# Two-layer transformer block: cross-attention, self-attention, routed and grouped expert feed-forwards

A Trainium2 kernel in Tile, and a series of changes to it. Each change is traced through the code, then its result is given.

The kernel keeps the residual `X` for 2048 tokens in SBUF as sixteen slices of 128 tokens and works through eight batches of two slices each. In the first layer, `together` interleaves generators so that the scores of one unit, the values of the unit before it and the preparation of a batch for later units are issued side by side; a unit's `finish` adds its result to `X` one unit later. Tokens are then ranked per expert on VectorE and TensorE, scattered to `xs` in DRAM by indirect DMA, run through fifteen expert tiles and gathered back from `ys`. The second layer runs cross-attention again, chooses one token of each group of 32 for each of 128 sub-experts, and applies the grouped feed-forward through `PT`, `inner` and `RT`. Dependencies between instructions on a tile are tracked in program order and become semaphore waits, or queue order only between two TensorE instructions, and the `bufs` of each pool or tile limits how many tiles of one tag live at once.

## The inputs

The reference program's inputs, by name, type and shape:

~~~text
x: float32 [8, 256, 256]
ctx_1024: float32 [8, 120, 256]
condB_tau: float32 [8]
fside_BxS2_0: float32 [8, 120]
L0_xcond_Wq: float32 [256, 256]
L0_xcond_bq: float32 [256]
L0_xcond_Wk: float32 [256, 256]
L0_xcond_bk: float32 [256]
L0_xcond_Wv: float32 [256, 256]
L0_xcond_bv: float32 [256]
L0_xcond_Wo: float32 [256, 256]
L0_xcond_bo: float32 [256]
L0_ffn_ln1_g: float32 [256]
L0_ffn_ln1_b: float32 [256]
L0_ffn_ln2_g: float32 [256]
L0_ffn_ln2_b: float32 [256]
L0_ffn_wq: float32 [256, 256]
L0_ffn_bq: float32 [256]
L0_ffn_wk: float32 [256, 256]
L0_ffn_bk: float32 [256]
L0_ffn_wv: float32 [256, 256]
L0_ffn_bv: float32 [256]
L0_ffn_wo: float32 [256, 256]
L0_ffn_bo: float32 [256]
L0_ffn_gate_w: float32 [256, 8]
L0_ffn_gate_b: float32 [8]
L0_ffn_w1: float32 [8, 256, 1024]
L0_ffn_b1: float32 [8, 1024]
L0_ffn_w2: float32 [8, 1024, 256]
L0_ffn_b2: float32 [8, 256]
L1_xcond_Wq: float32 [256, 256]
L1_xcond_bq: float32 [256]
L1_xcond_Wk: float32 [256, 256]
L1_xcond_bk: float32 [256]
L1_xcond_Wv: float32 [256, 256]
L1_xcond_bv: float32 [256]
L1_xcond_Wo: float32 [256, 256]
L1_xcond_bo: float32 [256]
L1_ffn_Wc: float32 [256, 32, 4]
L1_ffn_bc: float32 [32, 4]
L1_ffn_W1: float32 [32, 4, 256, 32]
L1_ffn_b1: float32 [32, 4, 32]
L1_ffn_W2: float32 [32, 4, 256, 32]
L1_ffn_b2: float32 [32, 4, 256]
~~~

## The kernel

This version passes the check below.

~~~python
from contextlib import ExitStack
import numpy as np
import concourse.bass as bass
import concourse.tile as tile
from concourse import mybir
from concourse._compat import with_exitstack
F32 = mybir.dt.float32
I32 = mybir.dt.int32
AF = mybir.ActivationFunctionType
ALU = mybir.AluOpType
AX = mybir.AxisListType
PSUM = bass.MemoryType.PSUM
DRAM = bass.MemoryType.DRAM
P = 128
B, S, D, H, DK = 8, 256, 256, 16, 16
SK = 120
NT = B * S
NTT = NT // P
E, F = 8, 1024
NF = F // P
TM = 256
NMT = NT // TM + E - 1
NE, NS, ES, G = 32, 4, 32, 32
NES = NE * NS
NG = NT // G
EPS = 1e-5
ISQ = 0.25
COLS = ["L0_xcond_bq", "L0_xcond_bk", "L0_ffn_bq", "L0_ffn_bk", "L0_ffn_ln1_g", "L0_ffn_ln1_b",
        "L0_ffn_ln2_g", "L0_ffn_ln2_b", "L1_xcond_bq", "L1_xcond_bk", "L1_ffn_bc"]
ROWS = ["L0_xcond_bv", "L0_xcond_bo", "L0_ffn_bv", "L0_ffn_bo", "L1_xcond_bv", "L1_xcond_bo",
        "L0_ffn_gate_b", "condB_tau", "fside_BxS2_0"]
ROW_N = [D, D, D, D, D, D, E, B, B * SK]
CONSTS = {"ident": P, "before": P, "ones": P, "hmask": 8, "gmask": 4, "eminus": E, "part": 1,
          "tie": G, "thresh": NT // TM, "tiles": NMT, "nhalf": 2}
W1N = 2 * F + NF
def together(*tasks):
    live = [[0.0, 1.0 / n, g] for g, n in tasks]
    while live:
        nxt = min(live, key=lambda x: x[0])
        nxt[0] += nxt[1]
        if next(nxt[2], StopIteration) is StopIteration:
            live.remove(nxt)
def constants():
    p = np.arange(P)[:, None]
    full = lambda row: np.broadcast_to(np.asarray(row, np.float32)[None, :], (P, len(row)))
    parts = {
        "ident": np.eye(P),
        "before": p < np.arange(P)[None, :],
        "ones": np.ones((P, P)),
        "hmask": p // DK == np.arange(8)[None, :],
        "gmask": p // G == np.arange(4)[None, :],
        "eminus": full(np.arange(E) - E),
        "part": p,
        "tie": full(np.linspace(0.0, 1e-6, G)),
        "thresh": full(np.arange(NT // TM) * TM),
        "tiles": full(np.arange(NMT)),
        "nhalf": np.full((P, 2), -0.5),
    }
    return np.concatenate([np.asarray(parts[k], np.float32) for k in CONSTS], axis=1)
@with_exitstack
def block_kernel(ctx: ExitStack, tc: tile.TileContext, a: dict, out: bass.AP):
    nc = tc.nc
    V, A, T, GP = nc.vector, nc.scalar, nc.tensor, nc.gpsimd
    const = ctx.enter_context(tc.tile_pool(name="const", bufs=1))
    state = ctx.enter_context(tc.tile_pool(name="state", bufs=1))
    small = ctx.enter_context(tc.tile_pool(name="small", bufs=4))
    dram = ctx.enter_context(tc.tile_pool(name="scratch", bufs=1, space=DRAM))
    cst = const.tile([P, sum(CONSTS.values())], F32, name="cst")
    nc.sync.dma_start(out=cst, in_=a["cst"])
    k, at = {}, 0
    for name, n in CONSTS.items():
        k[name] = cst[:, at:at + n]
        at += n
    ident = k["ident"]
    col = const.tile([P, a["cols"].shape[1]], F32, name="col")
    nc.sync.dma_start(out=col, in_=a["cols"])
    cols, at = {}, 0
    for name in COLS:
        n = 1 if name == "L1_ffn_bc" else 2
        cols[name] = col[:, at:at + n]
        at += n
    row = const.tile([P, sum(ROW_N)], F32, name="row")
    nc.scalar.dma_start(out=row, in_=a["rows"].partition_broadcast(P))
    rows, at = {}, 0
    for name, n in zip(ROWS, ROW_N):
        rows[name] = row[:, at:at + n]
        at += n
    tau = rows["condB_tau"]
    ctxT = const.tile([P, 2, B * SK], F32, name="ctxT")
    nc.scalar.dma_start(out=ctxT, in_=a["ctxT"].rearrange("(c p) t -> p c t", p=P))
    delta = rows["fside_BxS2_0"]
    V.tensor_scalar_mul(delta, delta, ISQ)
    def load_w(pool, name, n=D, eng=None):
        t = pool.tile([P, 2, n], F32, name="w_" + name)
        (eng or nc.sync).dma_start(out=t, in_=a[name].rearrange("(c p) n -> p c n", p=P))
        return t
    X = state.tile([P, NTT, D], F32, name="X")
    for b in range(B):
        nc.sync.dma_start(
            out=X[:, 2 * b:2 * b + 2, :],
            in_=a["x"][b * S:(b + 1) * S, :].rearrange("(i p) d -> p i d", p=P),
        )
    xs = dram.tile([NMT * TM, D], F32, name="xs")
    ys = dram.tile([NMT * TM, D], F32, name="ys")
    def norm(dst, src, n=2):
        stats = small.tile([P, n, 6], F32, name="stats")
        mv = small.tile([P, n, 2], F32, name="mv")
        ve = small.tile([P, n], F32, name="ve")
        rstd = small.tile([P, n], F32, name="rstd")
        for i in range(n):
            V.bn_stats(stats[:, i, :], src[:, i, :])
            V.bn_aggr(mv[:, i, :], stats[:, i, :])
        V.tensor_scalar(ve, mv[:, :, 1], EPS, None, ALU.add)
        GP.tensor_tensor(rstd, ve, k["nhalf"][:, :n], ALU.pow)
        for i in range(n):
            V.tensor_scalar(
                dst[:, i, :], src[:, i, :], mv[:, i, 0:1], rstd[:, i:i + 1],
                ALU.subtract, ALU.mult,
            )
    def attention_kit(ctx2, ps_bufs=(2, 2, 2)):
        work = ctx2.enter_context(tc.tile_pool(name="work", bufs=2))
        ps_sc = ctx2.enter_context(tc.tile_pool(name="ps_sc", bufs=ps_bufs[0], space=PSUM))
        ps_tr = ctx2.enter_context(tc.tile_pool(name="ps_tr", bufs=ps_bufs[1], space=PSUM))
        ps_mm = ctx2.enter_context(tc.tile_pool(name="ps_mm", bufs=ps_bufs[2], space=PSUM))
        def transposed(src):
            tp = ps_tr.tile([P, 2, 2, P], F32, name="tr")
            for c in range(2):
                for i in range(2):
                    T.transpose(tp[:, c, i, :], src[:, i, c * P:(c + 1) * P], ident)
            return tp.rearrange("p c i t -> p c (i t)")
        def project_T(dst, w, xT, bias, scale=None):
            pq = ps_mm.tile([P, 2, S], F32, name="mm")
            for m in range(2):
                for c in range(2):
                    T.matmul(pq[:, m, :], w[:, c, m * P:(m + 1) * P], xT[:, c, :],
                             start=c == 0, stop=c == 1)
            for m in range(2):
                if scale is None:
                    V.tensor_scalar(dst[:, m, :], pq[:, m, :], bias[:, m:m + 1], None, ALU.add)
                else:
                    V.tensor_scalar(dst[:, m, :], pq[:, m, :], bias[:, m:m + 1], scale,
                                    ALU.add, ALU.mult)
        def spread(dst, kT, n):
            for m in range(2):
                GP.tensor_tensor(
                    dst[m],
                    kT[:, m, :].unsqueeze(1).to_broadcast([P, 8, n]),
                    k["hmask"].unsqueeze(2).to_broadcast([P, 8, n]),
                    ALU.mult,
                )
        def keys(b, w):
            pk = ps_mm.tile([P, 2, S], F32, name="mm")
            kT = work.tile([P, 2, SK], F32, name="kT")
            for m in range(2):
                for c in range(2):
                    T.matmul(pk[:, m, :SK], w["k"][:, c, m * P:(m + 1) * P],
                             ctxT[:, c, b * SK:(b + 1) * SK], start=c == 0, stop=c == 1)
            for m in range(2):
                A.activation(kT[:, m, :], pk[:, m, :SK], AF.Identity, bias=w["bk"][:, m:m + 1])
            return kT
        def cross_prep(u, w, b):
            xn = work.tile([P, 2, D], F32, name="xn")
            norm(xn, X[:, 2 * b:2 * b + 2, :])
            kT = keys(b, w)
            kbd = [work.tile([P, 8, SK], F32, name="kbd", bufs=4) for _ in range(2)]
            spread(kbd, kT, SK)
            yield
            pv = ps_mm.tile([P, 512], F32, name="mm")
            for c in range(2):
                T.matmul(pv[:SK, :D], ctxT[:, c, b * SK:(b + 1) * SK], w["v"][:, c, :],
                         start=c == 0, stop=c == 1)
            v = work.tile([P, D], F32, name="v")
            V.tensor_tensor(v[:SK, :], pv[:SK, :D], w["bv"][:SK, :], ALU.add)
            yield
            tp = transposed(xn)
            xT = work.tile([P, 2, S], F32, name="xT")
            A.copy(xT, tp)
            yield
            qT = work.tile([P, 2, S], F32, name="qT")
            project_T(qT, w["q"], xT, w["bq"], ISQ)
            u.update(q=qT, k=kbd, v=v)
        def cross_scores(u, r, b, t):
            r["sums"] = small.tile([P, H], F32, name="sums")
            r["probs"] = []
            for m in range(2):
                sc = ps_sc.tile([P, 8, P], F32, name="sc")
                for j in range(2):
                    T.matmul(sc[:, 4 * j:4 * j + 4, :SK], u["q"][:, m, t * P:(t + 1) * P],
                             u["k"][m][:, 4 * j:4 * j + 4, :], start=True, stop=True)
                p = work.tile([P, 8, SK], F32, name="p", bufs=4)
                V.scalar_tensor_tensor(
                    p, sc[:, :, :SK], tau[:, b:b + 1],
                    delta[:, b * SK:(b + 1) * SK].unsqueeze(1).to_broadcast([P, 8, SK]),
                    ALU.mult, ALU.add,
                )
                top = small.tile([P, 8], F32, name="top")
                V.tensor_reduce(top, p, AX.X, ALU.max, negate=True)
                for h in range(8):
                    A.activation(p[:, h, :], p[:, h, :], AF.Exp, bias=top[:, h:h + 1],
                                 accum_out=r["sums"][:, 8 * m + h:8 * m + h + 1])
                r["probs"].append(p)
                yield
        def cross_values(u, r):
            po = ps_mm.tile([P, 512], F32, name="mm")
            v, held = u["v"], []
            def weigh():
                g, pT = held.pop(0)
                for i in range(4):
                    h = 4 * g + i
                    T.matmul(po[:, h * DK:(h + 1) * DK], pT[:SK, i, :],
                             v[:SK, h * DK:(h + 1) * DK], start=True, stop=True)
            for g in range(4):
                tp = ps_tr.tile([P, 4, P], F32, name="tr")
                for i in range(4):
                    h = 4 * g + i
                    T.transpose(tp[:SK, i, :], r["probs"][h // 8][:, h % 8, :], ident)
                pT = work.tile([P, 4, P], F32, name="pT", bufs=3)
                V.tensor_copy(pT[:SK], tp[:SK])
                held.append((g, pT))
                if g > 0:
                    weigh()
                yield
            weigh()
            r["po"] = po
        def self_prep(u, w, b):
            xin = work.tile([P, 2, D], F32, name="xin", bufs=2)
            norm(xin, X[:, 2 * b:2 * b + 2, :])
            n1 = work.tile([P, 2, D], F32, name="xn")
            norm(n1, xin)
            yield
            yield
            tp = transposed(n1)
            hT = work.tile([P, 2, S], F32, name="xT")
            for c in range(2):
                V.tensor_scalar(hT[:, c, :], tp[:, c, :], cols["L0_ffn_ln1_g"][:, c:c + 1],
                                cols["L0_ffn_ln1_b"][:, c:c + 1], ALU.mult, ALU.add)
            yield
            kT = work.tile([P, 2, S], F32, name="kTs", bufs=1)
            project_T(kT, w["k"], hT, w["bk"])
            kbd = [work.tile([P, 8, S], F32, name="kbds", bufs=3) for _ in range(2)]
            spread(kbd, kT, S)
            yield
            qT = work.tile([P, 2, S], F32, name="qTs")
            project_T(qT, w["q"], hT, w["bq"], ISQ)
            yield
            pv = ps_mm.tile([P, 2, D], F32, name="mm")
            for i in range(2):
                for c in range(2):
                    T.matmul(pv[:, i, :], hT[:, c, i * P:(i + 1) * P], w["v"][:, c, :],
                             start=c == 0, stop=c == 1)
            v = work.tile([P, 2, D], F32, name="vs")
            V.tensor_tensor(v, pv, w["bv"].unsqueeze(1).to_broadcast([P, 2, D]), ALU.add)
            xm = work.tile([P, 2, D], F32, name="xm")
            u.update(xin=xin, q=qT, k=kbd, v=v, xm=xm)
        def self_scores(u, r, b, t):
            r["sums"] = small.tile([P, H], F32, name="sums")
            r["probs"] = []
            for g in range(4):
                sc = ps_sc.tile([P, 4, S], F32, name="sc")
                m, h0 = g // 2, 4 * (g % 2)
                for j in range(2):
                    T.matmul(sc[:, 2 * j:2 * j + 2, :], u["q"][:, m, t * P:(t + 1) * P],
                             u["k"][m][:, h0 + 2 * j:h0 + 2 * j + 2, :], start=True, stop=True)
                top = small.tile([P, 4], F32, name="tops")
                V.tensor_reduce(top, sc, AX.X, ALU.max, negate=True)
                p = work.tile([P, 4, S], F32, name="ps", bufs=5)
                for h in range(4):
                    A.activation(p[:, h, :], sc[:, h, :], AF.Exp, bias=top[:, h:h + 1],
                                 accum_out=r["sums"][:, 4 * g + h:4 * g + h + 1])
                r["probs"].append(p)
                yield
        def self_values(u, r):
            po = ps_mm.tile([P, 512], F32, name="mm")
            v, held = u["v"], []
            def weigh():
                g, pT = held.pop(0)
                for i in range(4):
                    h, c = 2 * g + i // 2, i % 2
                    T.matmul(po[:, h * DK:(h + 1) * DK], pT[:, i, :],
                             v[:, c, h * DK:(h + 1) * DK], start=c == 0, stop=c == 1)
            for g in range(8):
                tp = ps_tr.tile([P, 4, P], F32, name="tr")
                for i in range(4):
                    h, c = 2 * g + i // 2, i % 2
                    T.transpose(tp[:, i, :], r["probs"][h // 4][:, h % 4, c * P:(c + 1) * P],
                                ident)
                pT = work.tile([P, 4, P], F32, name="pT", bufs=3)
                V.tensor_copy(pT, tp)
                held.append((g, pT))
                if g > 0:
                    weigh()
                yield
            weigh()
            r["po"] = po
        def project_out(r, w):
            rs = small.tile([P, H], F32, name="rs")
            V.reciprocal(rs, r["sums"])
            o = work.tile([P, H, DK], F32, name="o")
            V.tensor_tensor(o, r["po"][:, :D].rearrange("p (h d) -> p h d", h=H),
                            rs.unsqueeze(2).to_broadcast([P, H, DK]), ALU.mult)
            of = o.rearrange("p h d -> p (h d)")
            tp = ps_tr.tile([P, 4, P], F32, name="tr")
            for c in range(2):
                T.transpose(tp[:, c, :], of[:, c * P:(c + 1) * P], ident)
            oT = work.tile([P, 2, P], F32, name="oT")
            A.copy(oT, tp[:, :2, :])
            py = ps_mm.tile([P, 512], F32, name="mm")
            for c in range(2):
                T.matmul(py[:, :D], oT[:, c, :], w["o"][:, c, :], start=c == 0, stop=c == 1)
            y = work.tile([P, D], F32, name="y")
            V.tensor_tensor(y, py[:, :D], w["bo"], ALU.add)
            return y
        class Kit:
            pass
        kit = Kit()
        for f in (transposed, cross_prep, cross_scores, cross_values, self_prep,
                  self_scores, self_values, project_out):
            setattr(kit, f.__name__, f)
        kit.work, kit.ps_mm, kit.ps_tr, kit.ps_sc = work, ps_mm, ps_tr, ps_sc
        return kit
    def weights(pool, pre, tail):
        w = {n: load_w(pool, pre + "W" + n if tail else pre + "w" + n) for n in "qkvo"}
        for n in "qk":
            w["b" + n] = cols[pre + "b" + n]
        for n in "vo":
            w["b" + n] = rows[pre + "b" + n]
        return w
    logits = state.tile([P, NTT, E], F32, name="logits")
    with ExitStack() as ca:
        wpool = ca.enter_context(tc.tile_pool(name="wA", bufs=1))
        w0 = weights(wpool, "L0_xcond_", True)
        wf = weights(wpool, "L0_ffn_", False)
        gate = load_w(wpool, "L0_ffn_gate_w", E)
        zero = wpool.tile([P, D], F32, name="zero")
        GP.memset(zero, 0.0)
        nc.scalar.dma_start(
            out=xs.rearrange("(n p) d -> p n d", p=P),
            in_=zero.unsqueeze(1).to_broadcast([P, NMT * TM // P, D]),
        )
        N2 = wpool.tile([P, NTT, D], F32, name="N2")
        with ExitStack() as cb:
            kit = attention_kit(cb)
            work, ps_mm = kit.work, kit.ps_mm
            def route(b, xm):
                n2 = N2[:, 2 * b:2 * b + 2, :]
                norm(n2, xm)
                yield
                tp = kit.transposed(n2)
                hT = work.tile([P, 2, S], F32, name="xT")
                for c in range(2):
                    V.tensor_scalar(hT[:, c, :], tp[:, c, :], cols["L0_ffn_ln2_g"][:, c:c + 1],
                                    cols["L0_ffn_ln2_b"][:, c:c + 1], ALU.mult, ALU.add)
                yield
                pg = ps_mm.tile([P, 512], F32, name="mm")
                for i in range(2):
                    for c in range(2):
                        T.matmul(pg[:, i * E:(i + 1) * E], hT[:, c, i * P:(i + 1) * P],
                                 gate[:, c, :], start=c == 0, stop=c == 1)
                V.tensor_tensor(
                    logits[:, 2 * b:2 * b + 2, :],
                    pg[:, :2 * E].rearrange("p (i e) -> p i e", i=2),
                    rows["L0_ffn_gate_b"].unsqueeze(1).to_broadcast([P, 2, E]), ALU.add,
                )
            def finish_cross(u, r, b, t):
                x = X[:, 2 * b + t, :]
                GP.tensor_tensor(x, x, kit.project_out(r, w0), ALU.add)
            def finish_self(u, r, b, t):
                y = kit.project_out(r, wf)
                GP.tensor_tensor(u["xm"][:, t, :], u["xin"][:, t, :], y, ALU.add)
                x = X[:, 2 * b + t, :]
                GP.tensor_tensor(x, x, u["xm"][:, t, :], ALU.add)
            uc, us = [{} for _ in range(B)], [{} for _ in range(B)]
            units = []
            for b in range(B + 1):
                for t in range(2):
                    if b < B:
                        units.append(("c", b, t))
                    if b > 0:
                        units.append(("s", b - 1, t))
            together((kit.cross_prep(uc[0], w0, 0), 4))
            last = None
            def values():
                kind, u, r = last[:3]
                return (kit.cross_values(u, r), 5) if kind == "c" else (kit.self_values(u, r), 9)
            def finish():
                (finish_cross if last[0] == "c" else finish_self)(*last[1:])
            for kind, b, t in units:
                r, u = {}, (uc if kind == "c" else us)[b]
                if kind == "s" and t == 0 and b in (0, B - 1):
                    if last[0] == "c":
                        together(values())
                        finish()
                        together((kit.self_prep(u, wf, b), 6))
                    else:
                        together(values(), (kit.self_prep(u, wf, b), 6))
                        finish()
                    last = None
                tasks = [(kit.cross_scores(u, r, b, t), 2) if kind == "c"
                         else (kit.self_scores(u, r, b, t), 4)]
                if last is not None:
                    tasks.append(values())
                if kind == "c" and t == 0 and b > 1:
                    tasks.append((kit.self_prep(us[b - 1], wf, b - 1), 6))
                if kind == "c" and t == 1 and b + 1 < B:
                    tasks.append((kit.cross_prep(uc[b + 1], w0, b + 1), 4))
                if kind == "c" and t == 1 and b > 1:
                    tasks.append((route(b - 2, us[b - 2]["xm"]), 3))
                together(*tasks)
                if last is not None:
                    finish()
                last = (kind, u, r, b, t)
            together(values())
            finish()
            for b in range(B - 2, B):
                together((route(b, us[b]["xm"]), 3))
        slot = state.tile([P, NTT], I32, name="slot")
        wrow = state.tile([P, NMT], I32, name="wrow")
        erow = state.tile([P, NMT], I32, name="erow")
        with tc.tile_pool(name="route", bufs=1) as rp, tc.tile_pool(
            name="ps_r", bufs=1, space=PSUM
        ) as ps_r:
            top = rp.tile([P, NTT], F32, name="r_top")
            V.tensor_reduce(top, logits, AX.X, ALU.max)
            hit = rp.tile([P, NTT, E], F32, name="r_hit")
            V.tensor_tensor(hit, logits, top.unsqueeze(2).to_broadcast([P, NTT, E]), ALU.is_equal)
            em = k["eminus"].unsqueeze(1).to_broadcast([P, NTT, E])
            V.tensor_tensor(hit, hit, em, ALU.mult)
            first = rp.tile([P, NTT], F32, name="r_first")
            V.tensor_reduce(first, hit, AX.X, ALU.min)
            oh = rp.tile([P, NTT, E], F32, name="r_oh")
            V.tensor_tensor(oh, em, first.unsqueeze(2).to_broadcast([P, NTT, E]), ALU.is_equal)
            ohf = oh.rearrange("p j e -> p (j e)")
            rank = ps_r.tile([P, NTT, E], F32, name="rank")
            T.matmul(rank.rearrange("p j e -> p (j e)"), k["before"], ohf, start=True, stop=True)
            cnt = ps_r.tile([P, NTT, E], F32, name="cnt")
            T.matmul(cnt.rearrange("p j e -> p (j e)"), k["ones"], ohf, start=True, stop=True)
            off = rp.tile([P, NTT + 1, E], F32, name="r_off")
            V.memset(off[:, 0, :], 0.0)
            for j in range(NTT):
                V.tensor_tensor(off[:, j + 1, :], off[:, j, :], cnt[:, j, :], ALU.add)
            total = off[:, NTT, :]
            nk = NT // TM
            more = rp.tile([P, E, nk], F32, name="r_more")
            V.tensor_tensor(more, total.unsqueeze(2).to_broadcast([P, E, nk]),
                            k["thresh"].unsqueeze(1).to_broadcast([P, E, nk]), ALU.is_gt)
            ntile = rp.tile([P, E], F32, name="r_ntile")
            V.tensor_reduce(ntile, more, AX.X, ALU.add)
            tend = rp.tile([P, E], F32, name="r_tend")
            V.tensor_copy(tend[:, 0:1], ntile[:, 0:1])
            for e in range(1, E):
                V.tensor_tensor(tend[:, e:e + 1], tend[:, e - 1:e], ntile[:, e:e + 1], ALU.add)
            base = rp.tile([P, E], F32, name="r_base")
            V.tensor_tensor(base, tend, ntile, ALU.subtract)
            V.tensor_scalar_mul(base, base, float(TM))
            where = rp.tile([P, NTT, E], F32, name="r_where")
            V.tensor_tensor(where, rank, off[:, :NTT, :], ALU.add)
            V.tensor_tensor(where, where, base.unsqueeze(1).to_broadcast([P, NTT, E]), ALU.add)
            V.tensor_tensor(where, where, oh, ALU.mult)
            slotf = rp.tile([P, NTT], F32, name="r_slot")
            V.tensor_reduce(slotf, where, AX.X, ALU.add)
            V.tensor_copy(slot, slotf)
            past = rp.tile([P, NMT, E], F32, name="r_past")
            V.tensor_tensor(past, tend.unsqueeze(1).to_broadcast([P, NMT, E]),
                            k["tiles"].unsqueeze(2).to_broadcast([P, NMT, E]), ALU.is_le)
            ex = rp.tile([P, NMT], F32, name="r_ex")
            V.tensor_reduce(ex, past, AX.X, ALU.add)
            V.tensor_scalar(ex, ex, float(E - 1), None, ALU.min)
            V.tensor_copy(erow, ex)
            V.tensor_scalar(ex, ex, float(P), k["part"], ALU.mult, ALU.add)
            V.tensor_copy(wrow, ex)
        for j in range(NTT):
            GP.indirect_dma_start(
                out=xs, out_offset=bass.IndirectOffsetOnAxis(ap=slot[:, j:j + 1], axis=0),
                in_=N2[:, j, :], in_offset=None,
            )
    with ExitStack() as cm:
        wm = cm.enter_context(tc.tile_pool(name="wM", bufs=3))
        mw = cm.enter_context(tc.tile_pool(name="mwork", bufs=2))
        ps_x = cm.enter_context(tc.tile_pool(name="ps_x", bufs=2, space=PSUM))
        ps_h = cm.enter_context(tc.tile_pool(name="ps_h", bufs=3, space=PSUM))
        ps_y = cm.enter_context(tc.tile_pool(name="ps_y", bufs=3, space=PSUM))
        for i in range(NMT):
            w1 = wm.tile([P, W1N], F32, name="w1")
            GP.indirect_dma_start(
                out=w1, out_offset=None, in_=a["w1"],
                in_offset=bass.IndirectOffsetOnAxis(ap=wrow[:, i:i + 1], axis=0),
            )
            w2 = wm.tile([P, NF * D], F32, name="w2")
            GP.indirect_dma_start(
                out=w2, out_offset=None, in_=a["w2"],
                in_offset=bass.IndirectOffsetOnAxis(ap=wrow[:, i:i + 1], axis=0),
            )
            b2 = wm.tile([P, D], F32, name="b2")
            GP.indirect_dma_start(
                out=b2, out_offset=None, in_=a["b2"],
                in_offset=bass.IndirectOffsetOnAxis(ap=erow[:, i:i + 1], axis=0),
            )
            xg = mw.tile([P, 2, D], F32, name="xg", bufs=3)
            nc.sync.dma_start(
                out=xg, in_=xs[i * TM:(i + 1) * TM, :].rearrange("(i p) d -> p i d", p=P))
            tp = ps_x.tile([P, 2, 2, P], F32, name="trm")
            for c in range(2):
                for t in range(2):
                    T.transpose(tp[:, c, t, :], xg[:, t, c * P:(c + 1) * P], ident)
            xT = mw.tile([P, 2, TM], F32, name="xTm")
            for c in range(2):
                V.tensor_scalar(
                    xT[:, c, :], tp[:, c, :, :].rearrange("p i t -> p (i t)"),
                    cols["L0_ffn_ln2_g"][:, c:c + 1], cols["L0_ffn_ln2_b"][:, c:c + 1],
                    ALU.mult, ALU.add)
            mid = mw.tile([P, NF, TM], F32, name="mid")
            for f in range(NF):
                ph = ps_h.tile([P, TM], F32, name="ph")
                for c in range(2):
                    T.matmul(ph, w1[:, c * F + f * P:c * F + (f + 1) * P], xT[:, c, :],
                             start=c == 0, stop=c == 1)
                bias = w1[:, 2 * F + f:2 * F + f + 1]
                if f % 2 == 0:
                    A.activation(mid[:, f, :], ph, AF.Relu, bias=bias)
                else:
                    V.tensor_scalar(mid[:, f, :], ph, bias, 0.0, ALU.add, ALU.max)
            y = mw.tile([P, 2, D], F32, name="ym")
            for t in range(2):
                py = ps_y.tile([P, D], F32, name="pym")
                for f in range(NF):
                    T.matmul(py, mid[:, f, t * P:(t + 1) * P], w2[:, f * D:(f + 1) * D],
                             start=f == 0, stop=f == NF - 1)
                V.tensor_tensor(y[:, t, :], py, b2, ALU.add)
            nc.sync.dma_start(
                out=ys[i * TM:(i + 1) * TM, :].rearrange("(i p) d -> p i d", p=P), in_=y)
    late = ctx.enter_context(tc.tile_pool(name="late", bufs=1))
    permT = late.tile([P, NG, G], F32, name="permT")
    b1s = late.tile([P, NE], F32, name="b1s")
    nc.scalar.dma_start(out=b1s, in_=a["sb1"])
    b2s = late.tile([P, 2, NES], F32, name="b2s")
    nc.scalar.dma_start(out=b2s, in_=a["sb2"].rearrange("(c p) n -> p c n", p=P))
    with ExitStack() as cc:
        big = cc.enter_context(tc.tile_pool(name="big", bufs=1))
        w1p = cc.enter_context(tc.tile_pool(name="w1p", bufs=2))
        def load_w1s(q):
            t = w1p.tile([P, 2, NES * ES // 4], F32, name="w1s")
            n = NES * ES // 4
            nc.sync.dma_start(
                out=t,
                in_=a["sw1"].rearrange("(c p) n -> p c n", p=P)[:, :, q * n:(q + 1) * n])
            return t
        w1s = [load_w1s(q) for q in range(2)]
        PT = big.tile([P, 2, NES, NG], F32, name="PT")
        with ExitStack() as cb:
            wpool = cb.enter_context(tc.tile_pool(name="wC", bufs=1))
            w1c = weights(wpool, "L1_xcond_", True)
            wc = load_w(wpool, "L1_ffn_Wc", NES)
            kit = attention_kit(cb)
            work, ps_mm, ps_tr = kit.work, kit.ps_mm, kit.ps_tr
            def prep(u, b):
                yg = work.tile([P, 2, D], F32, name="yg")
                for i in range(2):
                    j = 2 * b + i
                    GP.indirect_dma_start(
                        out=yg[:, i, :], out_offset=None, in_=ys,
                        in_offset=bass.IndirectOffsetOnAxis(ap=slot[:, j:j + 1], axis=0),
                    )
                x = X[:, 2 * b:2 * b + 2, :]
                V.tensor_tensor(x, x, yg, ALU.add)
                yield
                yield from kit.cross_prep(u, w1c, b)
            def finish(u, r, b, t):
                x = X[:, 2 * b + t, :]
                GP.tensor_tensor(x, x, kit.project_out(r, w1c), ALU.add)
            def choose(b):
                n3 = work.tile([P, 2, D], F32, name="n3")
                norm(n3, X[:, 2 * b:2 * b + 2, :])
                yield
                tp = kit.transposed(n3)
                xT = work.tile([P, 2, S], F32, name="xT")
                A.copy(xT, tp)
                yield
                pl = ps_mm.tile([P, 8, 2 * G], F32, name="mm")
                plf = pl.rearrange("p g t -> p (g t)")[:, :S]
                for c in range(2):
                    T.matmul(plf, wc[:, c, :], xT[:, c, :], start=c == 0, stop=c == 1)
                lg = work.tile([P, 8, G], F32, name="lg")
                V.scalar_tensor_tensor(
                    lg, plf.rearrange("p (g t) -> p g t", t=G), cols["L1_ffn_bc"],
                    k["tie"].unsqueeze(1).to_broadcast([P, 8, G]), ALU.add, ALU.add)
                top = small.tile([P, 8], F32, name="top")
                V.tensor_reduce(top, lg, AX.X, ALU.max)
                pm = permT[:, 8 * b:8 * b + 8, :]
                V.tensor_tensor(pm, lg, top.unsqueeze(2).to_broadcast([P, 8, G]), ALU.is_equal)
                for i in range(2):
                    yield
                    tp = ps_tr.tile([P, 4, P], F32, name="tr")
                    T.transpose(tp[:, 0, :],
                                pm[:, 4 * i:4 * i + 4, :].rearrange("p g t -> p (g t)"), ident)
                    bd = work.tile([P, 4, NES], F32, name="bd")
                    V.tensor_tensor(bd, tp[:, 0, :].unsqueeze(1).to_broadcast([P, 4, NES]),
                                    k["gmask"].unsqueeze(2).to_broadcast([P, 4, NES]), ALU.mult)
                    g0 = 8 * b + 4 * i
                    for c in range(2):
                        pp = ps_mm.tile([P, 4, NES], F32, name="mm")
                        T.matmul(pp.rearrange("p g n -> p (g n)"), n3[:, i, c * P:(c + 1) * P],
                                 bd.rearrange("p g n -> p (g n)"), start=True, stop=True)
                        dst = PT[:, c, :, g0:g0 + 4]
                        src = pp.rearrange("p g n -> p n g")
                        if c == 0:
                            A.copy(dst, src)
                        else:
                            V.tensor_copy(dst, src)
            us = [{} for _ in range(B)]
            together((prep(us[0], 0), 5))
            last = None
            for b in range(B):
                for t in range(2):
                    r = {}
                    tasks = [(kit.cross_scores(us[b], r, b, t), 2)]
                    if last is not None:
                        tasks.append((kit.cross_values(last[0], last[1]), 5))
                    if t == 0 and b + 1 < B:
                        tasks.append((prep(us[b + 1], b + 1), 5))
                    if t == 1 and b > 0:
                        tasks.append((choose(b - 1), 5))
                    together(*tasks)
                    if last is not None:
                        finish(*last)
                    last = (us[b], r, b, t)
            together((kit.cross_values(last[0], last[1]), 5))
            finish(*last)
            together((choose(B - 1), 5))
        ipool = ctx.enter_context(tc.tile_pool(name="ipool", bufs=1, side="right"))
        inner = ipool.tile([P, NE, NG], F32, name="inner")
        w2s = ipool.tile([P, NE, D], F32, name="w2s")
        for q in range(4):
            (nc.sync if q % 2 else nc.scalar).dma_start(
                out=w2s[:, 8 * q:8 * q + 8, :],
                in_=a["sw2"].rearrange("p (e d) -> p e d", e=NE)[:, 8 * q:8 * q + 8, :])
        with tc.tile_pool(name="iwork", bufs=2) as iw, tc.tile_pool(
            name="ps_i", bufs=4, space=PSUM
        ) as ps_i:
            for q in range(NE // 8):
                pi = ps_i.tile([P, 8, NG], F32, name="pi")
                for e8 in range(8):
                    for s in range(NS):
                        n, r = (8 * q + e8) * NS + s, e8 * NS + s
                        for c in range(2):
                            T.matmul(pi[s * ES:(s + 1) * ES, e8, :],
                                     w1s[q][:, c, r * ES:(r + 1) * ES], PT[:, c, n, :],
                                     start=c == 0, stop=c == 1)
                if q + 2 < NE // 8:
                    w1s.append(load_w1s(q + 2))
                hb = iw.tile([P, 8, NG], F32, name="hb")
                V.tensor_tensor(hb, pi,
                                b1s[:, 8 * q:8 * q + 8].unsqueeze(2).to_broadcast([P, 8, NG]),
                                ALU.add)
                GP.tensor_scalar(inner[:, 8 * q:8 * q + 8, :], hb, 0.0, None, ALU.max)
    with ExitStack() as cd:
        big = cd.enter_context(tc.tile_pool(name="bigD", bufs=1))
        dw = cd.enter_context(tc.tile_pool(name="dwork", bufs=3))
        ps_d = cd.enter_context(tc.tile_pool(name="ps_d", bufs=4, space=PSUM))
        ps_t = cd.enter_context(tc.tile_pool(name="ps_t", bufs=2, space=PSUM))
        ps_o = cd.enter_context(tc.tile_pool(name="ps_o", bufs=2, space=PSUM))
        RT = big.tile([P, 2, NG, NE, NS], F32, name="RT")
        b2v = b2s.rearrange("p c (e s) -> p c e s", s=NS)
        for c in range(2):
            for q in range(NE // 8):
                for s in range(NS):
                    pr = ps_d.tile([P, 8, NG], F32, name="pr")
                    for e8 in range(8):
                        e = 8 * q + e8
                        T.matmul(pr[:, e8, :], w2s[s * ES:(s + 1) * ES, e, c * P:(c + 1) * P],
                                 inner[s * ES:(s + 1) * ES, e, :], start=True, stop=True)
                    V.tensor_tensor(
                        RT[:, c, :, 8 * q:8 * q + 8, s].rearrange("p g e -> p e g"), pr,
                        b2v[:, c, 8 * q:8 * q + 8, s].unsqueeze(2).to_broadcast([P, 8, NG]),
                        ALU.add)
        for j in range(NTT):
            R = dw.tile([P, 4, 2, P], F32, name="R")
            for c in range(2):
                tp = ps_t.tile([P, 4, P], F32, name="tpd")
                for g in range(4):
                    T.transpose(tp[:, g, :],
                                RT[:, c, 4 * j + g, :, :].rearrange("p e s -> p (e s)"), ident)
                if c == 0:
                    A.copy(R[:, :, c, :], tp)
                else:
                    V.tensor_copy(R[:, :, c, :], tp)
            po = ps_o.tile([P, D], F32, name="pod")
            for g in range(4):
                T.matmul(po[g * G:(g + 1) * G, :], permT[:, 4 * j + g, :],
                         R[:, g, :, :].rearrange("p c d -> p (c d)"), start=True, stop=True)
            o = dw.tile([P, D], F32, name="od")
            V.tensor_tensor(o, po, X[:, j, :], ALU.add)
            nc.sync.dma_start(out=out[j * P:(j + 1) * P, :], in_=o)
def _layout(inputs):
    g = {n: np.asarray(v) for n, v in inputs.items()}
    arr = {}
    arr["x"] = g["x"].reshape(NT, D)
    arr["ctxT"] = g["ctx_1024"].reshape(B * SK, D).T
    for n in "qkvo":
        arr[f"L0_xcond_W{n}"] = g[f"L0_xcond_W{n}"].T
        arr[f"L1_xcond_W{n}"] = g[f"L1_xcond_W{n}"].T
        arr[f"L0_ffn_w{n}"] = g[f"L0_ffn_w{n}"]
    arr["L0_ffn_gate_w"] = g["L0_ffn_gate_w"]
    arr["L1_ffn_Wc"] = g["L1_ffn_Wc"].reshape(D, NES)
    arr["cols"] = np.concatenate([g[n].reshape(-1, P).T for n in COLS], axis=1)
    arr["rows"] = np.concatenate([g[n].reshape(-1) for n in ROWS])
    w1 = g["L0_ffn_w1"].reshape(E, 2, P, F).transpose(0, 2, 1, 3).reshape(E * P, 2 * F)
    b1 = g["L0_ffn_b1"].reshape(E, NF, P).transpose(0, 2, 1).reshape(E * P, NF)
    arr["w1"] = np.concatenate([w1, b1], axis=1)
    arr["w2"] = g["L0_ffn_w2"].reshape(E, NF, P, D).transpose(0, 2, 1, 3).reshape(E * P, NF * D)
    arr["b2"] = g["L0_ffn_b2"]
    arr["sw1"] = g["L1_ffn_W1"].reshape(NES, D, ES).transpose(1, 0, 2).reshape(D, NES * ES)
    arr["sb1"] = g["L1_ffn_b1"].transpose(1, 2, 0).reshape(NS * ES, NE)
    arr["sw2"] = g["L1_ffn_W2"].transpose(1, 3, 0, 2).reshape(NS * ES, NE * D)
    arr["sb2"] = g["L1_ffn_b2"].reshape(NES, D).T
    arr["cst"] = constants()
    return {n: np.ascontiguousarray(v) for n, v in arr.items()}
def kernel(**inputs):
    import concourse.bacc as _bacc
    from concourse.bass_utils import run_bass_kernel_spmd as _run
    nc = _bacc.Bacc("TRN2", target_bir_lowering=False, num_devices=1)
    arrays, args = {}, {}
    for name, v in _layout(inputs).items():
        arrays[f"in_{name}_dram"] = v
        args[name] = nc.dram_tensor(
            f"in_{name}_dram", v.shape, mybir.dt.from_np(v.dtype), kind="ExternalInput").ap()
    out = nc.dram_tensor("out_0_dram", (NT, D), F32, kind="ExternalOutput").ap()
    with tile.TileContext(nc) as tc:
        block_kernel(tc, args, out)
    r = _run(nc, [arrays], core_ids=[0])
    return r.results[0]["out_0_dram"].reshape(B, S, D)
~~~

## The check

Each version is built for the chip and then run in the instruction-level simulator with its race detector on. The run must end, and the outputs must be finite and agree with the reference within bounds. A version can fail by a data race (a PSUM bank conflict among them), a semaphore race, a deadlock, NaN or inf, wrong values, a read of memory that it has not written, or a refusal by the build. The simulator fills memory that was never written with NaN and refuses most reads of bytes that still belong to an earlier tile. Tile gives a tile its slot at its first write; tiles of one tag take their slots in the order in which the code first writes them, while other ready work may be reordered; a deadlock over slots is found when the kernel is built.

## Change 1, to the kernel above

~~~diff
--- before.py
+++ after.py
@@ -379,27 +379,20 @@
                         units.append(("s", b - 1, t))
             together((kit.cross_prep(uc[0], w0, 0), 4))
             last = None
-            def values():
-                kind, u, r = last[:3]
-                return (kit.cross_values(u, r), 5) if kind == "c" else (kit.self_values(u, r), 9)
-            def finish():
-                (finish_cross if last[0] == "c" else finish_self)(*last[1:])
             for kind, b, t in units:
                 r, u = {}, (uc if kind == "c" else us)[b]
-                if kind == "s" and t == 0 and b in (0, B - 1):
-                    if last[0] == "c":
-                        together(values())
-                        finish()
-                        together((kit.self_prep(u, wf, b), 6))
-                    else:
-                        together(values(), (kit.self_prep(u, wf, b), 6))
-                        finish()
+                if kind == "s" and b == B - 1 and t == 0:
+                    together((kit.self_values(last[1], last[2]) if last[0] == "s"
+                              else kit.cross_values(last[1], last[2]), 8))
+                    (finish_self if last[0] == "s" else finish_cross)(*last[1:])
                     last = None
+                    together((kit.self_prep(u, wf, b), 6))
                 tasks = [(kit.cross_scores(u, r, b, t), 2) if kind == "c"
                          else (kit.self_scores(u, r, b, t), 4)]
                 if last is not None:
-                    tasks.append(values())
-                if kind == "c" and t == 0 and b > 1:
+                    tasks.append((kit.self_values(last[1], last[2]), 9) if last[0] == "s"
+                                 else (kit.cross_values(last[1], last[2]), 5))
+                if kind == "c" and t == 0 and 0 < b:
                     tasks.append((kit.self_prep(us[b - 1], wf, b - 1), 6))
                 if kind == "c" and t == 1 and b + 1 < B:
                     tasks.append((kit.cross_prep(uc[b + 1], w0, b + 1), 4))
@@ -407,10 +400,10 @@
                     tasks.append((route(b - 2, us[b - 2]["xm"]), 3))
                 together(*tasks)
                 if last is not None:
-                    finish()
+                    (finish_self if last[0] == "s" else finish_cross)(*last[1:])
                 last = (kind, u, r, b, t)
-            together(values())
-            finish()
+            together((kit.self_values(last[1], last[2]), 9))
+            finish_self(*last[1:])
             for b in range(B - 2, B):
                 together((route(b, us[b]["xm"]), 3))
         slot = state.tile([P, NTT], I32, name="slot")
~~~

The change inlines `values` and `finish`, narrows the drain-and-prepare branch to the last batch, and starts `self_prep` for batch 0 beside the scores of unit `("c", 1, 0)`. Two things are to be checked: whether each `self_prep` reads `X` after `finish_cross` has updated both halves of its batch, and whether the drain before the last batch runs the pending values and finish exactly once.

`units` begins `("c", 0, 0)`, `("c", 0, 1)`, `("c", 1, 0)`, `("s", 0, 0)`. A unit's finish is issued one unit later, after that unit's `together(*tasks)`. Batch 1 is prepared in `("c", 2, 0)`, and the finish of `("c", 1, 1)` stands at the end of `("s", 0, 1)`, which is earlier; batches 2 to 6 have the same spacing. Batch 0 is prepared in `("c", 1, 0)`, where `last` is still `("c", 0, 1)`. There `norm(xin, X[:, 2 * b:2 * b + 2, :])` precedes `finish_cross` in program order, and the tracked dependency keeps that order. It reads `X[:, 1, :]` without its cross-attention term.

At `("s", 7, 0)` `last` is `("s", 6, 1)`. The branch runs its values and finish, then sets `last = None`, so both later tests skip it. The drain runs once.

The narrowed branch never prepares batch 0 again. Its `xin` is wrong for tokens 128 to 255, enters their `xm` directly, and feeds the keys and values of the whole batch. The output carries wrong values.

Verdict: it gives wrong values.

Result: the version gave wrong values.

~~~text
output 0 (8, 256, 256): relative error 6.175e-02 (under 2e-2 is asked for); farthest at (0, 142, 171): 1.4672670364379883 for -1.1301392316818237
~~~

## Change 2, to the kernel above

~~~diff
--- before.py
+++ after.py
@@ -398,8 +398,9 @@
                 tasks = [(kit.cross_scores(u, r, b, t), 2) if kind == "c"
                          else (kit.self_scores(u, r, b, t), 4)]
                 if last is not None:
-                    tasks.append(values())
-                if kind == "c" and t == 0 and b > 1:
+                    tasks.append((kit.self_values(last[1], last[2]), 9) if last[0] == "s"
+                                 else (kit.cross_values(last[1], last[2]), 5))
+                if kind == "c" and t == 0 and 0 < b:
                     tasks.append((kit.self_prep(us[b - 1], wf, b - 1), 6))
                 if kind == "c" and t == 1 and b + 1 < B:
                     tasks.append((kit.cross_prep(uc[b + 1], w0, b + 1), 4))
@@ -407,10 +408,10 @@
                     tasks.append((route(b - 2, us[b - 2]["xm"]), 3))
                 together(*tasks)
                 if last is not None:
-                    finish()
+                    (finish_self if last[0] == "s" else finish_cross)(*last[1:])
                 last = (kind, u, r, b, t)
-            together(values())
-            finish()
+            together((kit.self_values(last[1], last[2]), 9))
+            finish_self(*last[1:])
             for b in range(B - 2, B):
                 together((route(b, us[b]["xm"]), 3))
         slot = state.tile([P, NTT], I32, name="slot")
~~~

The change inlines `values` and `finish` in the unit loop and after it, and lets unit `("c", 1, 0)` also run `self_prep` for batch 0, which the special branch still runs. Two things are to be checked: whether every reader of `us[0]` gets tiles computed from the fully updated `X`, and whether the slots of `kbds`, `xin` and `qTs` can serve both runs.

At `("c", 1, 0)` `last` is `("c", 0, 1)`, whose `finish_cross` follows `together(*tasks)`. The added `self_prep` therefore reads `X[:, 1, :]` before its update. The next unit, `("s", 0, 0)`, enters the branch with `last` at `("c", 1, 0)` and prepares batch 0 again, after both `finish_cross` calls of that batch. `u.update(xin=xin, q=qT, k=kbd, v=v, xm=xm)` replaces all five entries before `self_scores`, `self_values`, `finish_self` or `route` looks one up. `self_prep` never writes `X`. The inlined choices take the same `u` and `r` from `last`, which ends as `("s", 7, 1)`.

`kbds` has three slots. The first run's two tiles have no reader, so they are free once `spread` has written them; the second run takes its two from the three slots. Batch 1's pair is written in `("c", 2, 0)`, after the scores of `("s", 0, 1)`. `xin`, `qTs` and `vs` have two slots each: the first run's `xin` ends at `norm(n1, xin)`, its `qTs` and `vs` once they are written, so one slot of each is free for batch 1. The first `xm` is never written and takes no slot.

Verdict: it passes the check.

Result: the version passed the check.

## Change 3, to the kernel above

~~~diff
--- before.py
+++ after.py
@@ -398,8 +398,9 @@
                 tasks = [(kit.cross_scores(u, r, b, t), 2) if kind == "c"
                          else (kit.self_scores(u, r, b, t), 4)]
                 if last is not None:
-                    tasks.append(values())
-                if kind == "c" and t == 0 and b > 1:
+                    tasks.append((kit.self_values(last[1], last[2]), 9) if last[0] == "s"
+                                 else (kit.cross_values(last[1], last[2]), 5))
+                if kind == "c" and t == 0 and 0 < b:
                     tasks.append((kit.self_prep(us[b - 1], wf, b - 1), 6))
                 if kind == "c" and t == 1 and b + 1 < B:
                     tasks.append((kit.cross_prep(uc[b + 1], w0, b + 1), 4))
~~~

The change writes out the `values()` choice inside the unit loop and lets unit `("c", 1, 0)` run `self_prep` for batch 0 as well, while the special branch remains. Two things are to be checked: whether the tiles left in `us[0]` when `self_scores` reads them come from `X` after both `finish_cross` updates, and whether slots in `work` and `ps_mm` suffice for the added run.

`self_prep(us[0], wf, 0)` now runs in `("c", 1, 0)`, ahead of the `finish()` that updates `X[:, 1, :]`. The tiles it leaves in `us[0]` are early ones. No line reads them: the next unit is `("s", 0, 0)`, whose branch calls `finish()` for `("c", 1, 0)` and then prepares batch 0 anew. Both `finish_cross` calls of batch 0 stand before this second run. Its `u.update` overwrites `xin`, `q`, `k`, `v` and `xm` before `self_scores` starts.

`ps_mm` has two slots. In `("c", 1, 0)` `cross_values` holds `po` until `project_out`. Each `ps_mm` tile of `self_prep` is written and read with no `yield` between, so these follow one another through the second slot.

In `work`, `kTs` has one slot, freed by the first run's `spread`. `kbds` has three: the first pair has no reader and yields a slot as soon as it is written. `xin`, `qTs` and `vs` have two each, and the first run's tiles have no reader outside that run. The unit runs neither `cross_prep` nor `route`, so `xn` and `xT` each serve one tile of `self_prep`.

Verdict: it passes the check.

Result: the version passed the check.

## Change 4, to the kernel above

~~~diff
--- before.py
+++ after.py
@@ -627,31 +627,34 @@
             finish(*last)
             together((choose(B - 1), 5))
         ipool = ctx.enter_context(tc.tile_pool(name="ipool", bufs=1, side="right"))
-        inner = ipool.tile([P, NE, NG], F32, name="inner")
+        inner = ipool.tile([P, NE, NS, NG], F32, name="inner")
         w2s = ipool.tile([P, NE, D], F32, name="w2s")
         for q in range(4):
-            (nc.sync if q % 2 else nc.scalar).dma_start(
+            nc.scalar.dma_start(
                 out=w2s[:, 8 * q:8 * q + 8, :],
                 in_=a["sw2"].rearrange("p (e d) -> p e d", e=NE)[:, 8 * q:8 * q + 8, :])
-        with tc.tile_pool(name="iwork", bufs=2) as iw, tc.tile_pool(
+        with tc.tile_pool(name="iwork", bufs=3) as iw, tc.tile_pool(
             name="ps_i", bufs=4, space=PSUM
         ) as ps_i:
-            for q in range(NE // 8):
-                pi = ps_i.tile([P, 8, NG], F32, name="pi")
-                for e8 in range(8):
-                    for s in range(NS):
-                        n, r = (8 * q + e8) * NS + s, e8 * NS + s
-                        for c in range(2):
-                            T.matmul(pi[s * ES:(s + 1) * ES, e8, :],
-                                     w1s[q][:, c, r * ES:(r + 1) * ES], PT[:, c, n, :],
-                                     start=c == 0, stop=c == 1)
-                if q + 2 < NE // 8:
-                    w1s.append(load_w1s(q + 2))
-                hb = iw.tile([P, 8, NG], F32, name="hb")
-                V.tensor_tensor(hb, pi,
-                                b1s[:, 8 * q:8 * q + 8].unsqueeze(2).to_broadcast([P, 8, NG]),
-                                ALU.add)
-                GP.tensor_scalar(inner[:, 8 * q:8 * q + 8, :], hb, 0.0, None, ALU.max)
+            for e in range(0, NE, 2):
+                q, r = e // 8, e % 8
+                if r == 0 and 1 <= q < 3:
+                    w1s.append(load_w1s(q + 1))
+                pi = ps_i.tile([P, 2, NS, NG], F32, name="pi")
+                hb = iw.tile([P, 2, NS, NG], F32, name="hb")
+                for x in range(2):
+                    for c in range(2):
+                        T.matmul(
+                            pi[:, x, :, :].rearrange("p s g -> p (s g)"),
+                            w1s[q][:, c, (r + x) * P:(r + x + 1) * P],
+                            PT[:, c, (e + x) * NS:(e + x + 1) * NS, :].rearrange(
+                                "p s g -> p (s g)"),
+                            start=c == 0, stop=c == 1)
+                    A.activation(hb[:, x, :, :], pi[:, x, :, :], AF.Relu,
+                                 bias=b1s[:, e + x:e + x + 1])
+                V.tensor_tensor(
+                    inner[:, e:e + 2, :, :], hb,
+                    k["gmask"].unsqueeze(1).unsqueeze(3).to_broadcast([P, 2, NS, NG]), ALU.mult)
     with ExitStack() as cd:
         big = cd.enter_context(tc.tile_pool(name="bigD", bufs=1))
         dw = cd.enter_context(tc.tile_pool(name="dwork", bufs=3))
~~~

The change gives `inner` an `NS` axis and fills it by full-width matmuls, a Relu activation and a `gmask` multiply, leaving the loop that fills `RT` as it was. Two things are to be checked: whether each `w1s` reload finds a free `w1p` slot and lands before its matmuls, and whether `inner[s * ES:(s + 1) * ES, e, :]` still matches the extent of `pr[:, e8, :]`.

`load_w1s(0)` and `load_w1s(1)` fill both slots of `w1p`. `load_w1s(2)` is called at `e` = 8, after the last matmuls on quarter 0, which stand at `e` = 6, and quarter 2 is read from `e` = 16. `load_w1s(3)` is called at `e` = 16, after quarter 1's last matmuls at `e` = 14, and is read from `e` = 24. Every reload follows the last reader of its slot, and each matmul depends on the DMA into the tile it reads. This place holds.

`inner` is now `[P, NE, NS, NG]`, four axes. The loop that fills `RT` still takes `inner[s * ES:(s + 1) * ES, e, :]`, which names three of them, so the last `:` covers `NS` and `NG` stays whole. The moving operand has 32 partitions of 4 × 64 = 256 elements. Its destination `pr[:, e8, :]` comes from `[P, 8, NG]` and has 64.

A matmul computes `lhsT.T @ rhs`, as the Trainium skill's page "TensorE: Matmul & The Clock Gate" states, so the output needs as many columns as the moving operand. The first `T.matmul` into `pr` breaks this, and the shapes are fixed while the kernel is built.

Verdict: the build refuses it.

Result: the version was refused by the build.

~~~text
AssertionError: matmul output free dimension mismatch: expected 256 (rhs free dimension), but got 64
  line 731, in kernel: block_kernel(tc, args, out)
  line 672, in block_kernel: T.matmul(pr[:, e8, :], w2s[s * ES:(s + 1) * ES, e, c * P:(c + 1) * P],
~~~
